# A change to a kernel

A Trainium2 kernel in raw Bass. Each change is traced through the code before it is run; then its result is given, and at the end why.

## The inputs

From the reference program:

~~~python
kernel_name = 'mk_metaformer_d2_conv_nhwc128_r4_4540d4'
~~~

The reference program's inputs, by name, type and shape:

~~~text
x: float32 [16, 24, 24, 32]
L0_conv_Wf: float32 [32, 68]
L0_conv_bf: float32 [68]
L0_conv_k0: float32 [3, 3, 1, 32]
L0_conv_k1: float32 [5, 5, 1, 32]
L0_conv_k2: float32 [7, 7, 1, 32]
L0_conv_Wh: float32 [32, 32]
L0_conv_bh: float32 [32]
L0_conv_gamma: float32 [32]
L0_conv_beta: float32 [32]
L0_conv_Wp: float32 [32, 32]
L0_conv_bp: float32 [32]
L0_ffn_W: float32 [32, 32]
L0_ffn_V: float32 [32, 32]
L0_ffn_gamma: float32 [32]
L0_ffn_beta: float32 [32]
L1_conv_in_w: float32 [128, 32]
L1_conv_conv_w: float32 [64, 4]
L1_conv_conv_b: float32 [64]
L1_conv_x_w: float32 [34, 64]
L1_conv_dt_w: float32 [64, 2]
L1_conv_dt_b: float32 [64]
L1_conv_A_log: float32 [64, 16]
L1_conv_D: float32 [64]
L1_conv_out_w: float32 [32, 64]
L1_ffn_router_w: float32 [32, 8]
L1_ffn_router_b: float32 [8]
L1_ffn_expert_w: float32 [8, 32, 32]
L1_ffn_expert_b: float32 [8, 32]
~~~

## The kernel

This version passes the check below. Parts that the changes do not touch are left out, as marked.

~~~python
import numpy as np
import concourse.bass as bass
from concourse import mybir
from contextlib import ExitStack
B, H, W, C = 16, 24, 24, 32
L = H * W
HALF = L // 2
GROUPS = 4
J = B // GROUPS
N = J * L
LEVELS = 3
KS = [3, 5, 7]
TAP0 = [0, 9, 34]
TAPS = 83
PAD = 3
HP, WP = H + 2 * PAD, W + 2 * PAD
CHUNK = 24
CHUNKS = L // CHUNK
WARM = 16
DI, DS, DC = 64, 16, 4
T2 = B * L
# ... lines 22 to 28 stand in the diff
TI = N // TOK
NT = GROUPS * TI
XT = BANK // 128
BANKS_XT = (TI + XT - 1) // XT
MAIN = [("ident", 128), ("cent", 128), ("msel", 60), ("gavg", 128), ("fw", 128), ("vt", 128),
        ("xwd", 128), ("dtw", 128), ("bcw", 128), ("bsel", 2 * DS), ("inwx", DI), ("inwz", DI),
# ... lines 35 to 41 stand in the diff
    for name, width in fields:
        out[name] = slice(at, at + width)
        at += width
    return out, at
MAIN_AT, MAIN_W = places(MAIN)
FRONT_AT, FRONT_W = places(FRONT)
def build_program(nc, x_in, main_in, front_in, rows_in, experts_in, out):
# ... lines 49 to 51 left out
    with ctx:
        def sb(name, shape, dt=f32):
            return ctx.enter_context(nc.sbuf_tensor(name, shape, dt))[:, :]
        def sem(name):
            return ctx.enter_context(nc.semaphore(name))
        PM = sb("main_params", [128, MAIN_W])
        EWB = sb("experts", [128, GROUPS * EX * C])
        RSEL = sb("row_selectors", [128, 2 * J * 128])
# ... lines 60 to 64 left out
        X = sb("residual", [128, N])
        XN = sb("normed", [128, N])
        RING = sb("ring", [128, 8 * L])
        EPS = sb("eps", [128, 3])
        SM = sb("small", [128, 128])
# ... lines 70 to 73 left out
        BCD = nc.dram_tensor("bc_rows", (B, 2, 2, DS, L), f32, kind="Internal").ap()
        BIG = sb("big", [128, 4 * T2])
        PS = ctx.enter_context(nc.psum_tensor("banks", [128, 8, BANK], f32))
        pos = [0]
        def big(cols):
            v = BIG[:, pos[0]:pos[0] + cols]
            pos[0] += cols
# ... lines 81 to 94 stand in the diff
        YP = big(J * (L + 1)).rearrange("p (j t) -> p j t", j=J)
        ENDS = big(J * CHUNKS).rearrange("p (j c) -> p j c", j=J)
        DIFF = big(J * CHUNKS).rearrange("p (j c) -> p j c", j=J)
        SDIAG = big(128)
        EBF = big(2 * EX * C)
        EBT = big(EX * C).bitcast(bf16)
        pos[0] = 0
        XC = big(T2)
        GZ = big(T2)
        DT = [big(L) for _ in range(3)]
        DDIAG = big(128)
        CT = [big(L) for _ in range(10)]
        BT = [big(L) for _ in range(3)]
        DECAY = [big(L) for _ in range(3)]
        DTX = [big(L) for _ in range(2)]
        SPLIT = [big(L // 2).bitcast(bf16)[0:BR, :] for _ in range(4)]
        STAGE = [big(L)[64:128, :] for _ in range(3)]
        XNR = BIG[:, pos[0]:pos[0] + N]
        TMP = [big(L) for _ in range(2)]
        MORE = [big(L) for _ in range(2)]
        pos[0] = 0
        LG, PR, S1, S2, RST, CNT = (big(NT * EX) for _ in range(6))
        MROW = big(2 * NT)
        PROD = [big(2 * EX * C) for _ in range(6)]
# ... lines 119 to 130 stand in the diff
        Y_PAIR = 3
        POOL_U = (3, 7, 11, 15)
        V_AFTER, BC_AFTER = 1, 9
        AHEAD = 2
        PREPARED = 2
        def par(name):
            return PM[:, MAIN_AT[name]]
        def fpar(name):
            return PF[:, FRONT_AT[name]]
        def pair(p, rows=slice(0, 128)):
            return PS[rows, 2 * p:2 * p + 2, 0:HALF]
        def row(p):
            return PS[:, 2 * p:2 * p + 2, :].rearrange("p a c -> p (a c)")[:, 0:L]
        def img(t, j, rows=slice(0, 128)):
            return t[rows, j * L:(j + 1) * L].rearrange("p (a c) -> p a c", a=2)
        def pair_matmul(p, lhsT, rhs, at, rows=slice(0, 128), start=True, stop=True, again=False):
            for a in range(2):
                last = nc.tensor.matmul(PS[rows, 2 * p + a, 0:HALF], lhsT,
                                        rhs[:, bass.ds(at + a * HALF, HALF)], start=start, stop=stop,
                                        skip_group_check=again)
            return last
        x_loaded = [sem(f"x_loaded{j}") for j in range(J)]
        first_loaded = sem("first_loaded")
        main_loaded, front_loaded = sem("main_loaded"), sem("front_loaded")
        rows_loaded, experts_loaded = sem("rows_loaded"), sem("experts_loaded")
        consts_set = sem("consts_set")
# ... lines 157 to 168 stand in the diff
        wx_mm, wx_set, stats_set, stats_mm = sem("wx_mm"), sem("wx_set"), sem("stats_set"), sem("stats_mm")
        bn_step, var_set, sdev_set, sdiag_set = sem("bn_step"), sem("var_set"), sem("sdev_set"), sem("sdiag_set")
        y_zero, rec_mm, rec_y = sem("y_zero"), sem("rec_mm"), sem("rec_y")
# ... lines 172 to 188 left out
        lg_mm, lg_step, lg_sub, lg_exp, weights_set = (sem("lg_mm"), sem("lg_step"), sem("lg_sub"), sem("lg_exp"),
                                                       sem("weights_set"))
        halved = sem("halved")
# ... lines 192 to 202 stand in the diff
        for n in range(NTILES):
            USERS.append(("tile", n))
            if n // DS + PREPARED < B and n % DS == V_AFTER:
# ... lines 206 to 208 left out
        def place_of(user):
            return USERS.index(user) % 3
        def wait_place(engine, user):
            k = USERS.index(user)
            if k < 3:
                return
            kind, i = USERS[k - 3]
            engine.wait_ge({"tile": scanned, "v": v_set, "bc": low_set}[kind], i + 1)
# ... lines 217 to 219 left out
        def image(t, i):
            return t[:, i * L:(i + 1) * L]
        QUADS = [("conv", 0), ("conv", 1), ("conv", 2), ("rows", 0), ("conv", 3), ("rows", 1),
# ... lines 223 to 237 stand in the diff
                nc.tensor.matmul(PS[:, 6, :], IDLE[:, 0:128], IDLE, start=True, stop=True)
        def ln_pe(pe, n, src, ready):
            for j in range(J + 1):
                if j < J:
                    ready(j)
                    if j >= 2:
                        pe.wait_ge(ln_copy, n * J + j - 1)
                    pair_matmul(j % 2, par("cent"), src, j * L).then_inc(ln_cent, 1)
                if j == 1:
                    ready(J)
                if j >= 1:
                    i = j - 1
                    pe.wait_ge(ln_sq, n * J + i + 1)
                    for a in range(2):
                        r0 = GROUPS * (2 * i + a)
                        last = nc.tensor.matmul(PS[0:32, 7, 0:HALF], par("msel")[:, 28 - r0:60 - r0],
                                                SQ[i % 2][:, a * HALF:(a + 1) * HALF],
                                                start=r0 == 0, stop=r0 == 28)
                    last.then_inc(ln_var, 1)
            keep_warm(10)
            pe.wait_ge(ln_rstd, n + 1)
            if n == 0:
                pe.wait_ge(rows_loaded, 16)
                pe.wait_ge(consts_set, 8)
            for j in range(J):
                if j == 3:
                    pe.wait_ge(ln_out, n * J + 1)
                for a in range(2):
                    r = 2 * j + a
                    last = nc.tensor.matmul(PS[:, 2 * BACK_PAIR[j] + a, 0:HALF], RSEL[:, r * 128:(r + 1) * 128],
                                            STD, start=True, stop=True)
                last.then_inc(ln_back, 1)
        def bring_table(function, i):
            nc.scalar.activation(SPARE[:, i:i + 1], EPS[:, 0:1], function)
        def ln_act(act, n, eps, dst):
            bring_table(ACT.Sqrt, n)
            for j in range(J):
# ... lines 275 to 277 left out
                nc.scalar.activation(SQ[j % 2], dst[:, j * L:(j + 1) * L], ACT.Square).then_inc(ln_sq, 1)
            act.wait_ge(ln_var, n * J + J)
            nc.scalar.activation(STD[0:32, :], PS[0:32, 7, 0:HALF], ACT.Sqrt, bias=EPS[0:32, eps:eps + 1]).then_inc(ln_std, 1)
        def ln_dve(dve, n, dst):
            for j in range(J):
                dve.wait_ge(ln_cent, n * J + j + 1)
                nc.vector.tensor_copy(img(dst, j), pair(j % 2)).then_inc(ln_copy, 1)
# ... lines 285 to 287 left out
            for j in range(J):
                dve.wait_ge(ln_back, n * J + j + 1)
                nc.vector.tensor_tensor(img(dst, j), img(dst, j), pair(BACK_PAIR[j]), ALU.mult).then_inc(ln_out, 1)
# ... lines 291 to 300 left out
        def add_experts(dve, u):
            i, h = u // 2, u % 2
            dve.wait_ge(ex_prod, u + 1)
            nc.vector.tensor_reduce(YT4[:, 2 * h:2 * h + 2, i, :],
                                    PROD[u % 6].rearrange("p (t e c) -> p t c e", t=2, e=EX),
                                    AX.X, ALU.add).then_inc(ex_sum, 1)
        def finish_tiles(dve, m):
# ... lines 308 to 310 left out
            here = YT4[:, :, i0:i1, :].rearrange("p g i c -> p i g c")
            res = PS[:, m % 2, 0:(i1 - i0) * 128].rearrange("p (i g c) -> p i g c", g=GROUPS, c=C)
            nc.vector.tensor_tensor(here, here, res, ALU.add).then_inc(yt_set, 1)
        block = ctx.enter_context(nc.Block())
        @block.sync
        def _(sp):
            sp.dma_start(X[:, 0:L], x_in[:, 0:L]).then_inc(x_loaded[0], 16)
            first = MAIN_AT["msel"].stop
            sp.dma_start(PM[:, 0:first], main_in[:, 0:first]).then_inc(first_loaded, 16)
# ... lines 320 to 326 left out
            def spread_row(dst, b, w, s, loaded):
                for d in range(2):
                    sp.dma_start(dst[d * DI:(d + 1) * DI, :],
                                 BCD[b, w, d, s].unsqueeze(0).to_broadcast([DI, L])).then_inc(loaded, 16)
# ... lines 331 to 346 left out
            out_v = out.rearrange("(g p i) c -> p g (i c)", g=GROUPS, p=TOK)
            yt_v = YT.rearrange("p (g r) -> p g r", g=GROUPS)
            for m in range(0, BANKS_XT, 2):
                here = slice(XT * m * C, min(XT * (m + 2), TI) * C)
                sp.wait_ge(yt_set, min(m + 2, BANKS_XT))
                sp.dma_start(out_v[:, :, here], yt_v[:, :, here]).then_inc(stored, 16)
            sp.wait_ge(stored, 16 * ((BANKS_XT + 1) // 2))
        @block.gpsimd
        def _(pool):
            pool.dma_start(PF, front_in).then_inc(front_loaded, 16)
# ... lines 357 to 389 stand in the diff
            def step_sizes(b):
                pool.wait_ge(sp_set, b + 1)
                nc.gpsimd.tensor_tensor(DT[b % 3], DT[b % 3], TMP[b % 2], ALU.add).then_inc(dt_set, 1)
                pool.wait_ge(dt_set, b + 1)
                pool.wait_ge(xc_set, 2 * (b // GROUPS + 1))
# ... lines 395 to 397 left out
                nc.gpsimd.tensor_tensor(DTX[b % 2], DT[b % 3], image(XC, b), ALU.mult).then_inc(dtx_set, 1)
            def inputs_on_pool(n):
                m = POOL_TILES.index(n)
# ... lines 401 to 403 left out
                nc.gpsimd.tensor_tensor(SLOT[n % SLOTS], BT[m % 3], DTX[n // DS % 2], ALU.mult).then_inc(u_pool, 1)
            def weigh(n):
# ... lines 406 to 408 left out
                nc.gpsimd.tensor_tensor(slot, slot, CT[n % 10], ALU.mult).then_inc(weighted, 1)
# ... lines 410 to 417 left out
            for k, u in enumerate(POOL_SUMS):
# ... lines 419 to 421 left out
                for n, width in enumerate((4 * C, 2 * C)):
                    nc.gpsimd.tensor_tensor(halves[:, :, 0:width], halves[:, :, 0:width], halves[:, :, width:2 * width],
                                            ALU.add).then_inc(halved, 1)
                    pool.wait_ge(halved, 2 * k + n + 1)
                nc.gpsimd.tensor_tensor(YT4[:, 2 * h:2 * h + 2, i, :], halves[:, :, 0:C], halves[:, :, C:2 * C],
                                        ALU.add).then_inc(ex_sum_pool, 1)
        @block.scalar
        def _(act):
            act.wait_ge(consts_set, 4)
# ... lines 431 to 491 stand in the diff
                act.wait_ge(wx_mm, j + 1)
                nc.scalar.activation(img(WX, j), pair(j), ACT.Copy).then_inc(wx_set, 1)
            act.wait_ge(var_set, 1)
            nc.scalar.activation(SDEV, VAR, ACT.Sqrt, bias=EPS[:, 2:3]).then_inc(sdev_set, 1)
            bring_table(ACT.Sigmoid, 5)
            act.wait_ge(sdiag_set, 1)
            def recur(k):
                return nc.scalar.activation(YP[:, :, k + 1:k + 2 + CHUNK * (CHUNKS - 1):CHUNK],
                                            PS[:, k % 2, 0:J * CHUNKS].rearrange("p (j c) -> p j c", j=J),
                                            ACT.Sigmoid, bias=BBIAS)
            for q, k in enumerate(REC_STEPS):
# ... lines 503 to 512 left out
                        act.wait_ge(slow_mm, p * CHUNK + (k + 1))
                        recur(k).then_inc(slow_y, 1)
                act.wait_ge(slow_y, (CHUNKS - 2) * CHUNK + 1)
# ... lines 516 to 523 stand in the diff
                act.wait_ge(v_mm, b + 1)
                if b >= 3:
                    act.wait_ge(dtx_set, b - 2)
                nc.scalar.activation(img(DT[b % 3], 0), pair(p), ACT.Identity, bias=par("dtb")).then_inc(v_set, 1)
            def stage_rows(b, p):
# ... lines 529 to 531 left out
                nc.scalar.activation(img(STAGE[b % 3], 0, slice(0, 64)), pair(p, slice(64, 128)), ACT.Copy).then_inc(staged, 1)
                if b >= 4:
                    act.wait_ge(u_dve, (b - 3) * (DS - len(POOL_U)))
                nc.scalar.activation(img(SPLIT[b % 4], 0, slice(0, 96)), pair(p, slice(0, 96)), ACT.Copy).then_inc(high_set, 1)
            def middle(b, p):
                act.wait_ge(rest_mm, b + 1)
                nc.scalar.activation(img(SPLIT[b % 4], 0, slice(0, 64)), pair(p, slice(0, 64)), ACT.Copy).then_inc(middle_set, 1)
            def low(b, p):
                act.wait_ge(last_mm, b + 1)
                nc.scalar.activation(img(SPLIT[b % 4], 0, slice(0, 32)), pair(p, slice(0, 32)), ACT.Copy).then_inc(low_set, 1)
            def conv_out(u):
                act.wait_ge(conv_mm, u + 1)
                nc.scalar.activation(four(XC, u // 2, u % 2), quad(QUAD_OF[("conv", u)]), ACT.Silu, bias=par("convb")).then_inc(xc_set, 1)
            def z_out(u):
                act.wait_ge(z_mm, u + 1)
                nc.scalar.activation(four(GZ, u // 2, u % 2), quad(QUAD_OF[("z", u)]), ACT.Silu).then_inc(z_set, 1)
# ... lines 548 to 560 left out
            def softplus(b, step):
# ... lines 562 to 567 left out
                elif step == 1:
                    act.wait_ge(sp_step, 3 * b + 1)
                    nc.scalar.activation(TMP[b % 2], TMP[b % 2], ACT.Exp, scale=-1.0).then_inc(sp_step, 1)
                elif step == 2:
                    nc.scalar.activation(dt, dt, ACT.Relu).then_inc(sp_step, 1)
                else:
                    act.wait_ge(sp_step, 3 * b + 3)
                    nc.scalar.activation(TMP[b % 2], TMP[b % 2], ACT.Ln, bias=1.0).then_inc(sp_set, 1)
            for step in range(4):
                softplus(0, step)
            nc.scalar.activation(AEXP, par("alog"), ACT.Exp).then_inc(aexp_set, 1)
            def decay(n):
# ... lines 580 to 590 left out
                nc.scalar.activation(out, DT[b % 3], ACT.Exp, scale=ANEG[:, s:s + 1]).then_inc(decay_set, 1)
# ... lines 592 to 607 left out
            ln_act(act, 4, 2, XN)
# ... lines 609 to 611 left out
        def _(dve):
            nc.vector.memset(IDLE, 0.0).then_inc(consts_set, 1)
            for i, eps in enumerate((1e-6, 1e-3, 1e-5)):
                nc.vector.memset(EPS[:, i:i + 1], eps).then_inc(consts_set, 1)
            for rows in (slice(32, 64), slice(64, 128)):
                nc.vector.memset(RSEL[rows, :], 0.0).then_inc(consts_set, 1)
# ... lines 618 to 676 stand in the diff
            nc.vector.tensor_tensor(BPG, PS[:, 7, 0:1], fpar("bp"), ALU.add).then_inc(bp_set, 1)
            dve.wait_ge(bp_set, 1)
            for j in range(J):
                dve.wait_ge(proj_mm, j + 1)
                nc.vector.scalar_tensor_tensor(out=img(X, j), in0=pair(j), scalar=BPG, in1=img(X, j),
                                               op0=ALU.add, op1=ALU.add).then_inc(x1_set, 1)
            ln_dve(dve, 2, XN)
            nc.vector.memset(YP[:, :, 0:1], 0.0).then_inc(y_zero, 1)
            nc.vector.memset(YP[:, :, CHUNK - WARM:L:CHUNK], 0.0).then_inc(y_zero, 1)
            for i in range(2 * J):
                dve.wait_ge(wx_set, i // 2 + 1)
                nc.vector.bn_stats(STATS[:, 6 * i:6 * i + 6], WX[:, i * HALF:(i + 1) * HALF]).then_inc(stats_set, 1)
# ... lines 689 to 707 left out
            nc.vector.tensor_scalar(SDIAG, par("ident"), BSCALE, None, ALU.mult).then_inc(sdiag_set, 1)
# ... lines 709 to 722 left out
            nc.vector.tensor_tensor(XCW.rearrange("p (k d) -> p k d", k=DC), par("convw").rearrange("p (k d) -> p k d", k=DC),
                                    par("inwx").unsqueeze(1).to_broadcast([128, DC, DI]), ALU.mult).then_inc(xcw_set, 1)
            nc.vector.tensor_copy(SEL.rearrange("p (k c) -> p k c", c=DI),
                                  par("bsel")[0:BR, :].unsqueeze(2).to_broadcast([BR, 2 * DS, DI])).then_inc(sel_set, 1)
            nc.vector.tensor_scalar(NEGI[:, :], par("ident")[0:BR, 0:BR], -1.0, None, ALU.mult).then_inc(sel_set, 1)
            nc.vector.tensor_scalar(DDIAG, par("ident"), par("dvec"), None, ALU.mult).then_inc(sel_set, 1)
            dve.wait_ge(wdt_mm, 1)
            nc.vector.tensor_copy(WDT[:, :], PS[:, 3, 0:128]).then_inc(wdt_set, 1)
# ... lines 731 to 738 left out
            nc.vector.tensor_scalar(FLAG[0:1, 0:1], PS[0:1, 2, 0:1], 1.0, None, ALU.min).then_inc(flag_set, 1)
            for j in range(J):
                dve.wait_ge(rec_done, 1)
                nc.vector.tensor_tensor(X[:, j * L:(j + 1) * L], X[:, j * L:(j + 1) * L], YP[:, j, 1:L + 1],
                                        ALU.add).then_inc(x2_set, 1)
# ... lines 744 to 777 left out
            for j in range(J):
                for d in range(2):
# ... lines 780 to 783 left out
                    nc.vector.tensor_tensor(img(X, j), pair(p), img(X, j), ALU.add).then_inc(x3_set if d else x3_part, 1)
# ... lines 785 to 823 left out
            nc.vector.tensor_tensor(t3(PR), t3(S1), over(m), ALU.mult).then_inc(weights_set, 1)
            dve.wait_ge(weights_set, 1)
            for u in range(2 * TI):
# ... lines 827 to 832 left out
                nc.vector.tensor_tensor(PROD[u % 6].rearrange("p (t e c) -> p t e c", t=2, e=EX),
                                        PS[:, 2 + u % 6, :].rearrange("p (t e c) -> p t e c", t=2, e=EX),
                                        wts, ALU.mult).then_inc(ex_prod, 1)
# ... lines 836 to 842 left out
        def _(pe):
            def each(semaphore):
                return lambda j: pe.wait_ge(semaphore, min(j + 1, J))
            pe.wait_ge(consts_set, 1)
            keep_warm(12)
            pe.wait_ge(first_loaded, 16)
            ln_pe(pe, 0, X, lambda j: pe.wait_ge(x_loaded[j], 16) if j < J else None)
# ... lines 850 to 886 stand in the diff
            pe.wait_ge(bp_set, 1)
            for j in range(J):
                pair_matmul(j, WPG, XN, j * L).then_inc(proj_mm, 1)
            ln_pe(pe, 2, X, each(x1_set))
            pe.wait_ge(ln_out, 2 * J + J)
            for j in range(J):
                pair_matmul(j, par("fw"), XN, j * L).then_inc(wx_mm, 1)
            pe.wait_ge(wx_set, J)
            keep_warm(12)
            pe.wait_ge(bn_step, 3)
            nc.tensor.matmul(PS[:, 7, 0:2], par("gavg"), MEX, start=True, stop=True).then_inc(stats_mm, 1)
            nc.tensor.matmul(PS[:, 3, 0:128], par("xwd")[0:4, :], par("dtw")[0:4, :], start=True, stop=True).then_inc(wdt_mm, 1)
# ... lines 899 to 917 left out
            nc.tensor.matmul(PS[0:1, 2, 0:1], NDIFF, par("ones"), start=True, stop=True).then_inc(count_mm, 1)
# ... lines 919 to 930 left out
            def conv_unit(u):
                q, j, a = QUAD_OF[("conv", u)], u // 2, u % 2
                for k in reversed(range(DC)):
                    first = max(a * HALF, DC - 1 - k)
                    rhs = slice(j * L + first - (DC - 1) + k, j * L + (a + 1) * HALF - (DC - 1) + k)
                    for d, src in enumerate((XN, XNR)):
                        for g in range(GROUPS):
                            c = slice(C * g, C * (g + 1))
                            last = nc.tensor.matmul(PS[d * DI:(d + 1) * DI, 4 * q + g, first - a * HALF:HALF],
                                                    XCW[c, k * DI:(k + 1) * DI], src[c, rhs],
                                                    start=k == DC - 1, stop=k == 0)
                last.then_inc(conv_mm, 1)
            def z_unit(u):
                q, at = QUAD_OF[("z", u)], u * HALF
                for d, src in enumerate((XN, XNR)):
                    for g in range(GROUPS):
                        c = slice(C * g, C * (g + 1))
                        last = nc.tensor.matmul(PS[d * DI:(d + 1) * DI, 4 * q + g, 0:HALF], par("inwz")[c, :],
                                                src[c, at:at + HALF], start=True, stop=True)
                last.then_inc(z_mm, 1)
            def v_rows(b, p):
                pair_matmul(p, WDT, XC, b * L).then_inc(v_mm, 1)
# ... lines 953 to 962 left out
            for k, user in enumerate(QUADS):
                if k >= 2:
                    kind, i = QUADS[k - 2]
                    pe.wait_ge({"conv": xc_set, "z": z_set, "rows": low_set}[kind], i + 1)
                kind, i = user
# ... lines 968 to 1018 left out
            for j in range(J):
# ... lines 1020 to 1022 left out
                for d in range(2):
                    p, r = 2 * (j % 2) + d, slice(d * DI, (d + 1) * DI)
                    for a in range(2):
                        for g in range(GROUPS):
# ... lines 1027 to 1029 left out
                            last = nc.tensor.matmul(PS[C * g:C * (g + 1), 2 * p + a, 0:HALF], par("outw")[r, :],
                                                    y[:, a * HALF:(a + 1) * HALF], start=True, stop=True)
                    last.then_inc(out_mm, 1)
            ln_pe(pe, 4, X, lambda j: pe.wait_ge(x3_set, max(J - 1, min(j + 1, J))))
            pe.wait_ge(ln_out, 4 * J + J)
            for i in range(TI):
                last = nc.tensor.matmul(PS[:, i // (TI // 2), i % (TI // 2) * GROUPS * EX:(i % (TI // 2) + 1) * GROUPS * EX],
                                        tokens(XN, i), par("rw"), start=True, stop=True)
            last.then_inc(lg_mm, 1)
# ... lines 1039 to 1041 left out
            for i in range(TI):
                if i % XT == 0:
# ... lines 1044 to 1046 left out
                    for k in range(i, min(i + XT, TI)):
                        last = nc.tensor.matmul(PS[:, m % 2, (k - i) * 128:(k - i + 1) * 128], tokens(X, k),
                                                par("ident"), start=True, stop=True)
                    last.then_inc(xt_mm, 1)
                for h in range(2):
# ... lines 1052 to 1056 left out
                    nc.tensor.matmul(PS[:, 2 + u % 6, :], ONB, EBS, start=False, stop=True).then_inc(ex_mm, 1)
def lay_out(inputs):
# ... lines 1059 to 1067 left out
    def down(w, times=GROUPS):
        return np.tile(w.reshape(w.shape[0], -1), (times, 1))
    main, front = np.zeros((128, MAIN_W), f), np.zeros((128, FRONT_W), f)
    def put(name, w):
        where = MAIN_AT if name in MAIN_AT else FRONT_AT
        (main if name in MAIN_AT else front)[0:w.shape[0], where[name]] = w
    eye, one = np.eye(128, dtype=f), blocks(np.full((C, C), 1.0 / C, f))
# ... lines 1075 to 1080 left out
    rows = np.zeros((2 * J, GROUPS, 2 * J, GROUPS, C), f)
    for r in range(2 * J):
        for g in range(GROUPS):
            rows[r, g, r, g, :] = 1.0
    rows = rows.reshape(32, 2 * J * 128)
    put("gavg", np.tile(np.eye(C, dtype=f) / GROUPS, (GROUPS, GROUPS)))
    put("ones", np.ones((128, 1), f))
    wf, bf = a["L0_conv_Wf"], a["L0_conv_bf"]
    put("wq", blocks(wf[:, 0:C]))
    put("wctx", blocks(wf[:, C:2 * C]))
    for l in range(LEVELS + 1):
        put(f"wg{l}", blocks(np.tile(wf[:, 2 * C + l:2 * C + l + 1], (1, C))))
    put("bq", down(bf[0:C]))
    put("bctx", down(bf[C:2 * C]))
# ... lines 1095 to 1100 stand in the diff
    put("fw", blocks(a["L0_ffn_W"].T))
    put("vt", blocks(a["L0_ffn_V"].T))
    put("fgam", down(a["L0_ffn_gamma"]))
    put("fbet", down(a["L0_ffn_beta"]))
    iw, xw = a["L1_conv_in_w"], a["L1_conv_x_w"]
    put("inwx", np.tile(iw[0:DI].T, (GROUPS, 1)))
    put("inwz", np.tile(iw[DI:].T, (GROUPS, 1)))
    put("convw", np.tile(a["L1_conv_conv_w"].T.reshape(1, DC * DI), (128, 1)))
    put("xwd", blocks(xw[0:DR], 2))
    put("dtw", blocks(a["L1_conv_dt_w"].T, 2))
    bcw = np.zeros((2, DI, 4, 2, DS), f)
    for d in range(2):
        for part in range(4):
# ... lines 1114 to 1127 left out
    put("rb", np.tile(a["L1_ffn_router_b"].reshape(1, EX), (128, 1)))
# ... lines 1129 to 1143 left out
~~~

## The check

Each version is built for the chip and then run in the instruction-level simulator with its race detector on. The run must end, and the outputs must be finite and agree with the reference within bounds. A version can fail by a data race, a semaphore race, a deadlock, NaN or inf, wrong values, a read of memory that it has not written, or a refusal by the build. The simulator fills memory that was never written with NaN and refuses most reads of bytes that still belong to an earlier tile.

## Change 1, to the kernel above

~~~diff
--- before.py
+++ after.py
@@ -22,7 +22,6 @@
 DR = 2
 NTILES = B * DS
 BR = 3 * 2 * DS
-POOL_ROWS = [18, 18, H]
 EX = 8
 BANK = 512
 TOK = 128
@@ -35,7 +34,7 @@
         ("convw", DC * DI), ("outw", 32), ("rw", GROUPS * EX), ("rb", EX), ("eb", 2 * EX * C),
         ("convb", 1), ("dvec", 1), ("dtb", 1), ("alog", DS), ("fgam", 1), ("fbet", 1), ("ones", 1)]
 FRONT = [("wctx", 128), ("wq", 128), ("wg0", 128), ("wg1", 128), ("wg2", 128), ("wg3", 128),
-         ("wh", 128), ("wp", 128), ("taps", TAPS), ("bctx", 1), ("bq", 1), ("bg", 4), ("bh", 1),
+         ("wh", 128), ("wp", 128), ("unit", C), ("taps", TAPS), ("bctx", 1), ("bq", 1), ("bg", 4), ("bh", 1),
          ("gamma", 1), ("beta", 1), ("bp", 1)]
 def places(fields):
     at, out = 0, {}
@@ -81,14 +80,14 @@
             assert pos[0] <= 4 * T2
             return v
         PF = big(FRONT_W)
-        DIAG = big(TAPS * 128)
+        DIAG = big(TAPS * C)
         CP = [big(J * HP * WP).rearrange("p (j h w) -> p j h w", j=J, h=HP) for _ in range(2)]
+        XNT = big(N)
         QS = big(N)
-        GS = [big(N) for _ in range(LEVELS + 1)]
-        ACC = big(2 * L)
-        ALLC = big(N)
+        GLOBAL = big(N)
+        ALLC, ALLT = big(N), big(N)
         MT = big(N)
-        XO = MT
+        XO = big(N)
         WPG = big(128)
         pos[0] = 0
         WX = big(N)
@@ -119,12 +118,10 @@
         YT = big(NT * C)
         assert pos[0] <= T2
         SQ = [RING[:, i * L:(i + 1) * L] for i in range(2)]
-        POOL_ACC = RING[:, 2 * L:3 * L]
-        PROD3 = [RING[:, (5 + i) * L:(6 + i) * L] for i in range(3)]
         SLOT = [RING[:, i * L:(i + 1) * L] for i in range(8)] + MORE
         SLOTS = len(SLOT)
         AEXP, ANEG = SM[:, 0:DS], SM[:, DS:2 * DS]
-        GSUM, GGLOB, BPG = SM[:, 32:37], SM[:, 40:44], SM[:, 44:45]
+        GSUM, GTOTAL, GGLOB, BPG = SM[:, 32:40], SM[:, 40:44], SM[:, 44:48], SM[:, 50:51]
         MV, MEX, MEXT = SM[:, 48:50], SM[:, 52:54], SM[:, 54:56]
         MSQ, VAR, SDEV, RSD, BSCALE, MS, BBIAS, NDIFF = (SM[:, 56 + i:57 + i] for i in range(8))
         STATS, SPARE = SM[:, 64:64 + 48], SM[:, 112:128]
@@ -157,12 +154,11 @@
         ln_cent, ln_copy, ln_sq, ln_var = sem("ln_cent"), sem("ln_copy"), sem("ln_sq"), sem("ln_var")
         ln_std, ln_rstd, ln_back, ln_out = sem("ln_std"), sem("ln_rstd"), sem("ln_back"), sem("ln_out")
         pads_zero, diag_made = sem("pads_zero"), sem("diag_made")
-        ctx_mm, ctx_set, lin_mm, lin_set = sem("ctx_mm"), sem("ctx_set"), sem("lin_mm"), sem("lin_set")
-        tap_dve, tap_pe, gelu_set = sem("tap_dve"), sem("tap_pe"), sem("gelu_set")
-        diag2_made, prod_set, tap_pool = sem("diag2_made"), sem("prod_set"), sem("tap_pool")
-        gated_dve, gated_pool, ctx_sum_dve = sem("gated_dve"), sem("gated_pool"), sem("ctx_sum_dve")
-        gated, ctx_sum = sem("gated"), sem("ctx_sum")
-        glob_set, glob_added = sem("glob_set"), sem("glob_added")
+        ctx_mm, ctx_act, ctx_dve = sem("ctx_mm"), sem("ctx_act"), sem("ctx_dve")
+        tap_mm, gelu_set, lin_mm, lin_act, gated = (sem("tap_mm"), sem("gelu_set"), sem("lin_mm"), sem("lin_act"),
+                                                    sem("gated"))
+        half_added, total_set, glob_set, glob_added = (sem("half_added"), sem("total_set"), sem("glob_set"),
+                                                       sem("glob_added"))
         mod_mm, xo_set = sem("mod_mm"), sem("xo_set")
         wpg_set, bp_mm, bp_set = sem("wpg_set"), sem("bp_mm"), sem("bp_set")
         proj_mm, x1_set = sem("proj_mm"), sem("x1_set")
@@ -192,11 +188,15 @@
         ex_sum_pool = sem("ex_sum_pool")
         eb_step, eb_set, ex_mm, ex_prod, ex_sum = sem("eb_step"), sem("eb_set"), sem("ex_mm"), sem("ex_prod"), sem("ex_sum")
         xt_mm, yt_set, stored = sem("xt_mm"), sem("yt_set"), sem("stored")
-        DVE_PIECES = [(0, 0, H), (1, 0, H)]
-        PE_UNITS = [(2, POOL_ROWS[0], H - POOL_ROWS[0], 2), (3, 0, H // 2, 0), (3, H // 2, H // 2, 1)]
-        NP = 5
-        LINEAR_AFTER = [[], list(range(3, 20, 5)), list(range(1, 48, 3))]
-        GELU_OF = [[1, 2, 4, 5], [1, 2, 4, 5], [1, 2, 3, 4]]
+        LINEAR = [("turn", 0), ("turn", 1), ("q", 0), ("q", 1), ("global", 0), ("global", 1),
+                  ("gate0", 0), ("gate0", 1), ("gate1", 0), ("gate1", 1), ("gate2", 0), ("gate2", 1)]
+        LIN_ACT = [u for u in LINEAR if u[0] in ("turn", "q", "global")]
+        LIN_DVE = [u for u in LINEAR if u not in LIN_ACT]
+        LINEAR_AFTER = {(1, 0): {1 + 4 * i: LINEAR[i] for i in range(6)},
+                        (2, 0): {1 + 6 * i: LINEAR[6 + i] for i in range(4)},
+                        (2, 1): {24: LINEAR[10], 40: LINEAR[11]}}
+        def gelus(l, a):
+            return 2 * l + a if l < 2 else 4 + GROUPS * a
         POOL_TILES = [n for n in range(NTILES) if n % DS in POOL_U]
         DVE_TILES = [n for n in range(NTILES) if n % DS not in POOL_U]
         USERS = []
@@ -223,15 +223,14 @@
                  ("conv", 4), ("conv", 5), ("conv", 6), ("conv", 7)] + [("z", u) for u in range(2 * J)]
         QUAD_OF = {user: k % 2 for k, user in enumerate(QUADS)}
         REC_STEPS = list(range(CHUNK - WARM, CHUNK)) + 2 * list(range(CHUNK))
-        def inside(cp, j, r0=0, rows=H):
-            return cp[:, j, PAD + r0:PAD + r0 + rows, PAD:PAD + W]
-        def window(cp, l, tap, j, r0, rows):
-            dy, dx = tap // KS[l] - KS[l] // 2, tap % KS[l] - KS[l] // 2
-            return cp[:, j, PAD + r0 + dy:PAD + r0 + dy + rows, PAD + dx:PAD + dx + W]
-        def adds(l, t=0):
-            return TAP0[l] - l + max(t - 1, 0)
-        def rows_of(t, j, r0=0, rows=H):
-            return t[:, j * L + r0 * W:j * L + (r0 + rows) * W].rearrange("p (h w) -> p h w", w=W)
+        def half_of(t, a):
+            return t.rearrange("p (b h w) -> p b h w", b=GROUPS, w=W)[:, :, a * H // 2:(a + 1) * H // 2, :]
+        def inside(cp, a):
+            return cp[:, :, PAD + a * H // 2:PAD + (a + 1) * H // 2, PAD:PAD + W]
+        def quad(q):
+            return PS[:, 4 * q:4 * q + 4, 0:HALF]
+        def quad_rows(q):
+            return quad(q).rearrange("p b (h w) -> p b h w", w=W)
         BACK_PAIR = (2, 0, 1, 2)
         def keep_warm(times):
             for _ in range(times):
@@ -357,33 +356,13 @@
             pool.dma_start(RSEL[0:32, :], rows_in).then_inc(rows_loaded, 16)
             for cp in CP:
                 nc.gpsimd.memset(cp, 0.0).then_inc(pads_zero, 1)
-            pool.wait_ge(first_loaded, 16)
             pool.wait_ge(front_loaded, 16)
-            for t in range(TAP0[2]):
-                nc.gpsimd.tensor_scalar(DIAG[:, t * 128:(t + 1) * 128], par("ident"),
-                                        fpar("taps")[:, t:t + 1], None, ALU.mult).then_inc(diag_made, 1)
-            def add_taps(l):
-                for t in range(1, KS[l] ** 2):
-                    pool.wait_ge(prod_set, TAP0[l] + t + 1)
-                    if t >= 2:
-                        pool.wait_ge(tap_pool, adds(l, t))
-                    nc.gpsimd.tensor_tensor(POOL_ACC[:, 0:POOL_ROWS[l] * W], POOL_ACC[:, 0:POOL_ROWS[l] * W],
-                                            PROD3[(TAP0[l] + t) % 3][:, 0:POOL_ROWS[l] * W], ALU.add).then_inc(tap_pool, 1)
-            add_taps(0)
-            add_taps(1)
-            add_taps(2)
-            j = J - 1
-            total, part = ALLC[:, j * L:(j + 1) * L], MT[:, j * L:(j + 1) * L]
-            for l in (1, 2):
-                pool.wait_ge(lin_set, (l + 1) * J)
-                pool.wait_ge(gelu_set, NP * l + GELU_OF[l][j])
-                if l == 2:
-                    pool.wait_ge(ctx_sum, 1)
-                nc.gpsimd.tensor_tensor(rows_of(MT, j), inside(CP[(l + 1) % 2], j), rows_of(GS[l], j),
-                                        ALU.mult).then_inc(gated_pool, 1)
-                pool.wait_ge(gated, J)
-                pool.wait_ge(gated_pool, l)
-                nc.gpsimd.tensor_tensor(total, total, part, ALU.add).then_inc(ctx_sum, 1)
+            for l in range(LEVELS):
+                taps = slice(TAP0[l], TAP0[l] + KS[l] ** 2)
+                nc.gpsimd.tensor_tensor(DIAG.rearrange("p (t c) -> p t c", c=C)[:, taps, :],
+                                        fpar("unit").unsqueeze(1).to_broadcast([128, KS[l] ** 2, C]),
+                                        fpar("taps")[:, taps].unsqueeze(2).to_broadcast([128, KS[l] ** 2, C]),
+                                        ALU.mult).then_inc(diag_made, 1)
             for j in range(J):
                 pool.wait_ge(ln_out, 3 * J + j + 1)
                 nc.gpsimd.tensor_copy(XNR[:, j * L:(j + 1) * L], XN[:, j * L:(j + 1) * L][:, ::-1]).then_inc(turned, 1)
@@ -431,61 +410,32 @@
             ln_act(act, 0, 0, XN)
             act.wait_ge(front_loaded, 16)
             act.wait_ge(pads_zero, 2)
-            for j in range(J):
-                act.wait_ge(ctx_mm, j + 1)
-                for a in range(2):
-                    last = nc.scalar.activation(inside(CP[0], j, a * H // 2, H // 2),
-                                                PS[:, 2 * (j % 2) + a, 0:HALF].rearrange("p (h w) -> p h w", w=W),
-                                                ACT.Identity, bias=fpar("bctx"))
-                last.then_inc(ctx_set, 1)
-            def linear(i):
-                m, j = i // J, i % J
-                act.wait_ge(lin_mm, i + 1)
-                dst = (GS[0], GS[1], GS[2], QS, GS[3])[m]
-                bias = fpar("bq") if m == 3 else fpar("bg")[:, min(m, 3):min(m, 3) + 1]
-                nc.scalar.activation(img(dst, j), pair(2 + i % 2), ACT.Identity, bias=bias).then_inc(lin_set, 1)
+            act.wait_ge(ctx_mm, 1)
+            nc.scalar.activation(inside(CP[0], 0), quad_rows(0), ACT.Identity, bias=fpar("bctx")).then_inc(ctx_act, 1)
             bring_table(ACT.Gelu, 8)
+            def linear_out(u):
+                kind, a = u
+                act.wait_ge(lin_mm, LINEAR.index(u) + 1)
+                dst = {"turn": XNT, "q": QS, "global": GLOBAL}[kind]
+                bias = {"turn": 0.0, "q": fpar("bq"), "global": fpar("bg")[:, LEVELS:LEVELS + 1]}[kind]
+                nc.scalar.activation(half_of(dst, a), quad_rows(1), ACT.Identity, bias=bias).then_inc(lin_act, 1)
             for l in range(LEVELS):
                 dst = CP[(l + 1) % 2]
-                if l == 0:
-                    act.wait_ge(ctx_set, 3)
-                else:
-                    act.wait_ge(gelu_set, NP * l)
-                for t in range(KS[l] ** 2):
-                    n = TAP0[l] + t
-                    if t >= 1 and adds(l, t) >= 3:
-                        act.wait_ge(tap_pool, adds(l, t - 2) if t >= 3 else adds(l, 0))
-                    prod = POOL_ACC if t == 0 else PROD3[n % 3]
-                    nc.scalar.activation(rows_of(prod, 0, 0, POOL_ROWS[l]), window(CP[l % 2], l, t, 2, 0, POOL_ROWS[l]),
-                                         ACT.Identity, scale=fpar("taps")[:, n:n + 1]).then_inc(prod_set, 1)
-                    if l == 1:
-                        for m in range(2 * t, min(2 * t + 2, KS[2] ** 2)):
-                            nc.scalar.activation(DIAG[:, (TAP0[2] + m) * 128:(TAP0[2] + m + 1) * 128], par("ident"),
-                                                 ACT.Identity, scale=fpar("taps")[:, TAP0[2] + m:TAP0[2] + m + 1]
-                                                 ).then_inc(diag2_made, 1)
-                    if t in LINEAR_AFTER[l]:
-                        linear(LINEAR_AFTER[l].index(t) + (J if l == 2 else 0))
-                if l == 2:
-                    act.wait_ge(gated, J)
-                for i, (j, r0, rows) in enumerate(DVE_PIECES):
-                    act.wait_ge(tap_dve, 2 * (TAP0[l] + KS[l] ** 2 - 1) + i + 1)
-                    acc = ACC[:, j * L:j * L + rows * W].rearrange("p (h w) -> p h w", w=W)
-                    nc.scalar.activation(inside(dst, j, r0, rows), acc, ACT.Gelu,
-                                         accum_out=GSUM[:, i:i + 1] if l == 2 else None).then_inc(gelu_set, 1)
-                act.wait_ge(tap_pool, adds(l + 1) if l + 1 < LEVELS else TAPS - LEVELS)
-                nc.scalar.activation(inside(dst, 2, 0, POOL_ROWS[l]), rows_of(POOL_ACC, 0, 0, POOL_ROWS[l]),
-                                     ACT.Gelu, accum_out=GSUM[:, 2:3] if l == 2 else None).then_inc(gelu_set, 1)
-                if l < 2:
-                    act.wait_ge(tap_pe, 2 * l + 1)
-                    j, r0, rows, bank = PE_UNITS[0]
-                    nc.scalar.activation(inside(dst, j, r0, rows), PS[:, bank, 0:rows * W].rearrange("p (h w) -> p h w", w=W),
-                                         ACT.Gelu).then_inc(gelu_set, 1)
-                act.wait_ge(tap_pe, min(2 * l + 2, 5))
-                nc.scalar.activation(inside(dst, 3).rearrange("p (a h) w -> p a h w", a=2),
-                                     pair(0).rearrange("p a (h w) -> p a h w", w=W),
-                                     ACT.Gelu, accum_out=GSUM[:, 3:4] if l == 2 else None).then_inc(gelu_set, 1)
-            act.wait_ge(gelu_set, NP * LEVELS - 1)
-            nc.scalar.activation(GGLOB, GSUM[:, 0:4], ACT.Gelu, scale=1.0 / L).then_inc(glob_set, 1)
+                for a in range(2):
+                    if (l, a) == (1, 0):
+                        for u in LIN_ACT:
+                            linear_out(u)
+                    act.wait_ge(tap_mm, 2 * l + a + 1)
+                    if l < 2:
+                        nc.scalar.activation(inside(dst, a), quad_rows(a), ACT.Gelu).then_inc(gelu_set, 1)
+                        continue
+                    act.wait_ge(gated, 2)
+                    for i in range(GROUPS):
+                        k = GROUPS * a + i
+                        nc.scalar.activation(inside(dst, a)[:, i], quad_rows(a)[:, i], ACT.Gelu,
+                                             accum_out=GSUM[:, k:k + 1]).then_inc(gelu_set, 1)
+            act.wait_ge(total_set, 1)
+            nc.scalar.activation(GGLOB, GTOTAL, ACT.Gelu, scale=1.0 / L).then_inc(glob_set, 1)
             ln_act(act, 1, 1, XN)
             ln_act(act, 2, 2, XN)
             for j in range(J):
@@ -516,8 +466,6 @@
             act.sem_inc(rec_done, 1)
             ln_act(act, 3, 0, XN)
             bring_table(ACT.Silu, 6)
-            def quad(q):
-                return PS[:, 4 * q:4 * q + 4, 0:HALF]
             def four(t, j, a):
                 return t[:, j * N // J * GROUPS:(j + 1) * N // J * GROUPS].rearrange("p (g c) -> p g c", g=GROUPS)[:, :, a * HALF:(a + 1) * HALF]
             def step_inputs(b, p):
@@ -618,59 +566,36 @@
                 nc.vector.memset(STD[rows, :], 0.0).then_inc(consts_set, 1)
             ln_dve(dve, 0, XN)
             dve.wait_ge(front_loaded, 16)
-            for l in range(LEVELS):
-                src = CP[l % 2]
-                if l == 2:
-                    dve.wait_ge(lin_set, J)
-                    dve.wait_ge(gelu_set, NP)
-                    for j in range(J):
-                        nc.vector.tensor_tensor(rows_of(ALLC, j), inside(CP[1], j), rows_of(GS[0], j),
-                                                ALU.mult).then_inc(gated, 1)
-                for t in range(KS[l] ** 2):
-                    for i, (j, r0, rows) in enumerate(DVE_PIECES):
-                        if t == 0 and l == 0:
-                            dve.wait_ge(ctx_set, j + 1)
-                        elif t == 0:
-                            dve.wait_ge(gelu_set, NP * (l - 1) + GELU_OF[l - 1][j])
-                        n = 2 * (TAP0[l] + t) + i
-                        acc = ACC[:, j * L:j * L + rows * W].rearrange("p (h w) -> p h w", w=W)
-                        win = window(src, l, t, j, r0, rows)
-                        tap = fpar("taps")[:, TAP0[l] + t:TAP0[l] + t + 1]
-                        if t == 0:
-                            nc.vector.tensor_scalar(acc, win, tap, None, ALU.mult).then_inc(tap_dve, 1)
-                        else:
-                            dve.wait_ge(tap_dve, n - 1)
-                            nc.vector.scalar_tensor_tensor(out=acc, in0=win, scalar=tap, in1=acc, op0=ALU.mult,
-                                                           op1=ALU.add).then_inc(tap_dve, 1)
-            dve.wait_ge(lin_set, 2 * J)
-            dve.wait_ge(gelu_set, 2 * NP)
-            dve.wait_ge(gated, J)
-            def gate(l, j, n):
-                total = ALLC[:, j * L:(j + 1) * L]
-                nc.vector.tensor_tensor(rows_of(MT, j), inside(CP[(l + 1) % 2], j), rows_of(GS[l], j),
-                                        ALU.mult).then_inc(gated_dve, 1)
-                dve.wait_ge(gated_dve, n)
-                nc.vector.tensor_tensor(total, total, MT[:, j * L:(j + 1) * L], ALU.add).then_inc(ctx_sum_dve, 1)
-            for j in range(J - 1):
-                gate(1, j, j + 1)
-            dve.wait_ge(lin_set, 3 * J)
-            for j in range(J - 1):
-                dve.wait_ge(gelu_set, NP * 2 + GELU_OF[2][j])
-                dve.wait_ge(ctx_sum_dve, j + 1)
-                gate(2, j, J + j)
+            dve.wait_ge(pads_zero, 2)
+            dve.wait_ge(ctx_mm, 2)
+            nc.vector.tensor_scalar(inside(CP[0], 1), quad_rows(1), fpar("bctx"), None, ALU.add).then_inc(ctx_dve, 1)
+            def gate(l, a, q, dst):
+                dve.wait_ge(lin_mm, LINEAR.index((f"gate{l}", a)) + 1)
+                dve.wait_ge(gelu_set, gelus(l, a) + (1 if l < 2 else GROUPS))
+                nc.vector.scalar_tensor_tensor(out=half_of(dst, a), in0=quad_rows(q), scalar=fpar("bg")[:, l:l + 1],
+                                               in1=inside(CP[(l + 1) % 2], a), op0=ALU.add, op1=ALU.mult).then_inc(gated, 1)
+            for l, dst in ((0, ALLC), (1, ALLT)):
+                for a in range(2):
+                    gate(l, a, 1, dst)
             nc.vector.tensor_scalar(WPG, fpar("wp"), fpar("gamma"), None, ALU.mult).then_inc(wpg_set, 1)
+            gate(2, 0, 0, MT)
+            dve.wait_ge(gated, 5)
+            nc.vector.tensor_tensor(half_of(ALLC, 0), half_of(ALLC, 0), half_of(MT, 0), ALU.add).then_inc(half_added, 1)
+            dve.wait_ge(gelu_set, 4 + 2 * GROUPS)
+            nc.vector.tensor_tensor(GTOTAL, GSUM[:, 0:GROUPS], GSUM[:, GROUPS:2 * GROUPS], ALU.add).then_inc(total_set, 1)
+            gate(2, 1, 0, MT)
+            dve.wait_ge(gated, 6)
+            nc.vector.tensor_tensor(half_of(ALLC, 1), half_of(ALLC, 1), half_of(MT, 1), ALU.add).then_inc(half_added, 1)
             dve.wait_ge(glob_set, 1)
-            dve.wait_ge(lin_set, 5 * J)
-            dve.wait_ge(ctx_sum_dve, 2 * (J - 1))
-            for j in range(J):
-                if j == J - 1:
-                    dve.wait_ge(ctx_sum, 2)
+            dve.wait_ge(lin_act, len(LIN_ACT))
+            dve.wait_ge(half_added, 2)
+            for j in range(J):
                 here = slice(j * L, (j + 1) * L)
-                nc.vector.scalar_tensor_tensor(out=ALLC[:, here], in0=GS[LEVELS][:, here], scalar=GGLOB[:, j:j + 1],
+                nc.vector.scalar_tensor_tensor(out=ALLC[:, here], in0=GLOBAL[:, here], scalar=GGLOB[:, j:j + 1],
                                                in1=ALLC[:, here], op0=ALU.mult, op1=ALU.add).then_inc(glob_added, 1)
             for j in range(J):
                 dve.wait_ge(mod_mm, j + 1)
-                nc.vector.scalar_tensor_tensor(out=img(XO, j), in0=pair(j), scalar=fpar("bh"), in1=img(QS, j),
+                nc.vector.scalar_tensor_tensor(out=img(XO, j), in0=PS[:, j::J, 0:HALF], scalar=fpar("bh"), in1=img(QS, j),
                                                op0=ALU.add, op1=ALU.mult).then_inc(xo_set, 1)
             ln_dve(dve, 1, XN)
             dve.wait_ge(bp_mm, 1)
@@ -850,37 +775,69 @@
             pe.wait_ge(front_loaded, 16)
             pe.wait_ge(main_loaded, 16)
             pe.wait_ge(ln_out, J)
-            for j in range(J):
-                if j >= 2:
-                    pe.wait_ge(ctx_set, j - 1)
-                pair_matmul(j % 2, fpar("wctx"), XN, j * L).then_inc(ctx_mm, 1)
-            def linear(i):
-                if i >= 2:
-                    pe.wait_ge(lin_set, i - 1)
-                pair_matmul(2 + i % 2, fpar(["wg0", "wg1", "wg2", "wq", "wg3"][i // J]), XN, i % J * L).then_inc(lin_mm, 1)
-            pe.wait_ge(ctx_set, J)
+            def strips(q, weights, src, start, stop):
+                for r in range(GROUPS):
+                    rows = slice(C * r, C * (r + 1))
+                    for c in range(GROUPS):
+                        last = nc.tensor.matmul(PS[C * c:C * (c + 1), 4 * q + r, 0:HALF], weights(r)[rows, :], src(rows, c),
+                                                start=start, stop=stop)
+                return last
+            def own(w):
+                return lambda r: w[:, C * r:C * (r + 1)]
+            def plain(t, a):
+                return lambda rows, c: t[rows, c * L + a * HALF:c * L + (a + 1) * HALF]
+            for a in range(2):
+                strips(a, own(fpar("wctx")), plain(XN, a), True, True).then_inc(ctx_mm, 1)
+            def linear(u, q):
+                kind, a = u
+                k = LINEAR.index(u)
+                src = XN if kind in ("turn", "gate1") else XNT
+                if src is XNT:
+                    pe.wait_ge(lin_act, 2)
+                if k >= 1:
+                    before = LINEAR[k - 1]
+                    if before in LIN_ACT:
+                        pe.wait_ge(lin_act, LIN_ACT.index(before) + 1)
+                    else:
+                        pe.wait_ge(gated, LIN_DVE.index(before) + 1)
+                w = {"turn": par("ident"), "q": fpar("wq"), "global": fpar("wg3"), "gate0": fpar("wg0"),
+                     "gate1": fpar("wg1"), "gate2": fpar("wg2")}[kind]
+                strips(q, own(w), plain(src, a), True, True).then_inc(lin_mm, 1)
+            pe.wait_ge(ctx_act, 1)
+            pe.wait_ge(ctx_dve, 1)
             for l in range(LEVELS):
+                src, taps = CP[l % 2], KS[l] ** 2
+                pe.wait_ge(diag_made, l + 1)
                 if l >= 1:
-                    pe.wait_ge(gelu_set, NP * l)
-                taps = KS[l] ** 2
-                for t in range(taps):
-                    if l < 2:
-                        pe.wait_ge(diag_made, TAP0[l] + t + 1)
-                    else:
-                        pe.wait_ge(diag2_made, t + 1)
-                    for j, r0, rows, bank in PE_UNITS[0 if l < 2 else 1:]:
-                        last = nc.tensor.matmul(PS[:, bank, 0:rows * W], DIAG[:, (TAP0[l] + t) * 128:(TAP0[l] + t + 1) * 128],
-                                                window(CP[l % 2], l, t, j, r0, rows), start=t == 0, stop=t == taps - 1)
-                        if t == taps - 1 and bank != 0:
-                            last.then_inc(tap_pe, 1)
-                    if t in LINEAR_AFTER[l]:
-                        linear(LINEAR_AFTER[l].index(t) + (J if l == 2 else 0))
-            pe.wait_ge(lin_set, 5 * J)
-            keep_warm(12)
+                    pe.wait_ge(gelu_set, 2 * l)
+                for a in range(2):
+                    if (l, a) == (1, 1):
+                        pe.wait_ge(lin_act, len(LIN_ACT))
+                    if (l, a) == (2, 1):
+                        pe.wait_ge(gated, 4)
+                    for t in range(taps):
+                        n = TAP0[l] + t
+                        dy, dx = t // KS[l] - KS[l] // 2, t % KS[l] - KS[l] // 2
+                        r0, c0 = PAD + a * H // 2 + dy, PAD + dx
+                        last = strips(a, lambda r: DIAG[:, n * C:(n + 1) * C],
+                                      lambda rows, c: src[rows, c, r0:r0 + H // 2, c0:c0 + W], t == 0, t == taps - 1)
+                        u = LINEAR_AFTER.get((l, a), {}).get(t)
+                        if u is not None:
+                            if u == ("gate2", 0):
+                                pe.wait_ge(gelu_set, 4 + GROUPS)
+                            linear(u, 1 - a)
+                    last.then_inc(tap_mm, 1)
+            pe.wait_ge(gelu_set, 4 + 2 * GROUPS)
+            pe.wait_ge(gated, 6)
+            for a in range(2):
+                strips(a, own(fpar("wh")), plain(ALLT, a), True, False)
             for j in range(J):
                 pe.wait_ge(glob_added, j + 1)
-                pair_matmul(j, fpar("wh"), ALLC, j * L).then_inc(mod_mm, 1)
-            ln_pe(pe, 1, XO, each(xo_set))
+                for a in range(2):
+                    last = nc.tensor.matmul(PS[:, 4 * a + j, 0:HALF], fpar("wh"),
+                                            ALLC[:, j * L + a * HALF:j * L + (a + 1) * HALF], start=False, stop=True)
+                last.then_inc(mod_mm, 1)
+            ln_pe(pe, 1, XO, lambda j: pe.wait_ge(xo_set, 2 if j == 0 else J))
             pe.wait_ge(ln_out, 1 * J + J)
             nc.tensor.matmul(PS[:, 7, 0:1], fpar("wp"), fpar("beta"), start=True, stop=True).then_inc(bp_mm, 1)
             pe.wait_ge(wpg_set, 1)
@@ -1095,6 +1052,7 @@
     put("bg", np.tile(bf[2 * C:].reshape(1, -1), (128, 1)))
     put("wh", blocks(a["L0_conv_Wh"]))
     put("wp", blocks(a["L0_conv_Wp"]))
+    put("unit", np.tile(np.eye(C, dtype=f), (GROUPS, 1)))
     put("taps", np.concatenate([down(a[f"L0_conv_k{l}"].reshape(-1, C).T) for l in range(LEVELS)], 1))
     for name, key in (("bh", "bh"), ("gamma", "gamma"), ("beta", "beta"), ("bp", "bp")):
         put(name, down(a["L0_conv_" + key]))
~~~

### Trace

1. The hunks, in order.
- `POOL_ROWS` goes. `FRONT` gains `("unit", C)`.
- `DIAG` shrinks to `TAPS * C`. `XNT`, `GLOBAL` and `ALLT` are new, `XO` leaves `MT`, and `GS` and `ACC` go.
- `POOL_ACC` and `PROD3` in `RING` go. `GSUM`, `GTOTAL`, `GGLOB` and `BPG` move in `SM`.
- The front semaphores are renamed, among them `tap_mm`, `lin_act`, `gated`, `half_added` and `total_set`.
- `LINEAR`, `LIN_ACT`, `LIN_DVE` and `gelus` are new, and `LINEAR_AFTER` is redefined.
- `half_of`, `inside`, `quad` and `quad_rows` are new; quad 0 is banks 0-3 and quad 1 is banks 4-7.
- GpSimd builds all of `DIAG` in three instructions and adds no taps.
- ScalarE does context half 0, six linear halves and the Gelus. Its local `quad` moves outward.
- VectorE does context half 1, the gates, the sums and `GTOTAL`.
- TensorE uses `strips`, sixteen 32x32 products, for context, linears, taps and part of `wh`.
- `lay_out` puts `unit`.

2. Space. `FRONT_W` is 1024+32+83+10 = 1149. `DIAG` is 2656, `CP` 7200, seven `N` buffers 16128 and `WPG` 128. The total is 27261 of 36864 columns, so the assertion holds. In `SM`, 32:40, 40:44, 44:48 and column 50 miss `MV` at 48:50 and `MEX` at 52:54.

3. Layout. `strips` writes `PS[C * c:C * (c + 1), 4 * q + r, 0:HALF]` from rows of group r and image c. Each call therefore exchanges group and image.
- Context (`CP[0]`) is turned, level 0 (`CP[1]`) is original, level 1 (`CP[0]`) turned, level 2 (`CP[1]`) original.
- Does each gate match? Gate 0 and gate 2 read `XNT`, giving original. Gate 1 reads `XN`, giving turned. `q` and `global` read `XNT`, giving original.
- `ALLT` holds gate 1 turned, and `strips` with `wh` turns it back into bank 4a+image, the bank where `ALLC` is then added. The layouts agree.

4. Weights. `own(w)(r)[rows, :]` is diagonal block r of a `blocks` matrix. `DIAG[p, t*32+c]` is `unit[p,c] * taps[p,t]`, with `unit` the 32-wide identity repeated by group, so each row block is the tap's diagonal. The last slice is 34:83. GpSimd waits `front_loaded` before reading both; `ident` is no longer read there, so dropping `first_loaded` costs nothing.

5. PSUM tiles. Could two row tiles meet in a bank? Row tile r writes only bank 4q+r, and c selects the quadrant. The Trainium skill's PSUM page says `first_mm` clears its bank for the written quadrants alone, so sixteen tap groups stay apart. A linear between taps goes to the other quad. For `wh`, `start=True, stop=False` strips cover all four quadrants of each bank at columns 0:288; the full product with `start=False` then adds on set bits. TensorE keeps these in order.

6. Context and level 0. `pe.wait_ge(ln_out, J)` frees the norm's banks. ScalarE takes quad 0 after `ctx_mm` 1 and VectorE quad 1 after 2; both wait `pads_zero` 2. TensorE waits `ctx_act` and `ctx_dve`, so halo rows of both halves exist. Tap groups raise `tap_mm` to 1 and 2; Gelus raise `gelu_set` to 1 and 2.

7. Level 1, half 0, after `gelu_set` 2. Taps use quad 0; linears fall at t = 1, 5, 9, 13, 17, 21 of 25, in quad 1.
- `turn,0` needs no earlier linear. `turn,1` waits `lin_act` 1. `q,0` waits 2, so both halves of `XNT` exist. `global,1` waits 5.
- ScalarE runs all six `linear_out` calls before waiting `tap_mm` 3. Is there a cycle? TensorE needs only `lin_act`, which those calls supply, and `tap_mm` 3 comes later. None.
- The Gelu overwrites `CP[0]` half 0; its level 0 readers ended at `tap_mm` 2.
- Half 1 waits `lin_act` 6 before reusing quad 1.

8. Level 2, half 0, after `gelu_set` 4. Linears at t = 1, 7, 13, 19 use quad 1: gate 0 twice, gate 1 twice. Each after the first waits for the previous gate, `gated` 1, 2, 3. VectorE's gates wait `gelu_set` 1, 2, 3, 4 and so read finished halves. Does the level 2 Gelu overwrite `CP[1]` too early? `act.wait_ge(gated, 2)` holds it until gate 0 has read both halves, and level 1 taps ended at `tap_mm` 4. Four Gelus take `gelu_set` to 8.

9. Level 2, half 1. `pe.wait_ge(gated, 4)` frees quad 1. At t = 24 `pe.wait_ge(gelu_set, 4 + GROUPS)` is 8, so quad 0 is read out. `gate2,0` raises `lin_mm` to 11; VectorE raises `gated` to 5. At t = 40 `gate2,1` waits 5 and writes quad 0 again. `tap_mm` 6 follows t = 48, and `gelu_set` reaches 12.

10. Tail. VectorE waits `gated` 5, adds `ALLC` half 0, waits 12 and makes `GTOTAL` from columns 0:4 and 4:8, both indexed by image. Its last gate needs `lin_mm` 12, which precedes `tap_mm` 6. ScalarE makes `GGLOB` after `total_set`. `half_added` 2, `lin_act` 6 and `glob_set` cover the reads of `ALLC`, `GLOBAL` and `GGLOB`. TensorE waits `gelu_set` 12 and `gated` 6 before overwriting either quad. No cycle appears.

11. `PS[:, j::J, 0:HALF]` is banks j and j+4, the two halves of image j. While VectorE reads these, TensorE writes other banks. `ln_pe(1)` writes banks 0 and 1 after `xo_set` 2, when images 0 and 1 are read, and everything else after `xo_set` 4. `SQ` in `RING` has no other front user left.

12. Operand legality. Each VectorE gate takes one PSUM tensor and one SBUF tensor; GpSimd touches SBUF only. Is the shape of `scalar_tensor_tensor` allowed? `inside(...)` has free steps 900, 30 and 1, three dims that do not merge; `half_of` and `quad_rows` merge to two. The printed uses of this instruction before had at most two free dims, while `tensor_tensor` takes three in `PROD`. The skill's scalar-operand page says the three-3-D-pattern layout has no immediates, which makes room for a scalar doubtful; it does not give the layout of this instruction. No printed line closes this, so it stays as a refusal risk. The ScalarE Gelu over three free dims has a printed precedent in the removed `p a h w` form.

13. Completion. `tap_mm` rides the last strip. The TensorE page says matmuls finish in program order even across tiles, so one increment covers all sixteen. `last` is not replaced by a linear, since none falls on the final tap.

14. Weighing. Layouts, banks and waits all close. The riskiest new access is the level 2 Gelu over `CP[1]`, closed by `act.wait_ge(gated, 2)`. What remains is the three-dim operand of the gates, possible but unproven. The forecast is a pass.

Verdict before the run: it passes the check (chance of passing: 73 in 100).

### Result

The version was refused by the build.

~~~text
AssertionError: scalar_tensor_tensor: in1 lowers to [[36864, 128], [900, 4], [30, 12], [1, 24]], which has 3 free dimensions of more than one element; the compiler back end takes at most two besides the partition dimension (contiguous dimensions merge: slice or rearrange the operand so that they do, or issue one scalar_tensor_tensor per outer index) (the compiler back end: "ScalarTensorTensor instruction requires 2D or 3D inputs")
  line 1099, in kernel: build_program(nc, *args, out)
  line 559, in build_program: @block.vector
  line 579, in _: gate(l, a, 1, dst)
  line 575, in gate: nc.vector.scalar_tensor_tensor(out=half_of(dst, a), in0=quad_rows(q), scalar=fpar("bg")[:, l:l + 1],
~~~

## Trying a fix

Step 12 found this fault. The message's in1 is `inside(CP[(l + 1) % 2], a)` in `gate(0, 0, 1, ALLC)`: [900, 4], [30, 12] and [1, 24] cannot merge, against a limit of two free dimensions. One instruction per image removes the outer one; no other printed use needs it.

~~~diff
--- before.py
+++ after.py
@@ -573,6 +573,10 @@
                 dve.wait_ge(lin_mm, LINEAR.index((f"gate{l}", a)) + 1)
                 dve.wait_ge(gelu_set, gelus(l, a) + (1 if l < 2 else GROUPS))
-                nc.vector.scalar_tensor_tensor(out=half_of(dst, a), in0=quad_rows(q), scalar=fpar("bg")[:, l:l + 1],
-                                               in1=inside(CP[(l + 1) % 2], a), op0=ALU.add, op1=ALU.mult).then_inc(gated, 1)
+                for i in range(GROUPS):
+                    last = nc.vector.scalar_tensor_tensor(out=half_of(dst, a)[:, i], in0=quad_rows(q)[:, i],
+                                                          scalar=fpar("bg")[:, l:l + 1],
+                                                          in1=inside(CP[(l + 1) % 2], a)[:, i],
+                                                          op0=ALU.add, op1=ALU.mult)
+                last.then_inc(gated, 1)
             for l, dst in ((0, ALLC), (1, ALLT)):
                 for a in range(2):
~~~

With the image index fixed, in1 keeps [30, 12] and [1, 24], while in0 and the output merge to one run of 288. VectorE is in order, so the increment on the fourth instruction covers all four and every `gated` count stays 1 to 6. The TensorE block had not yet been built, so it may hide a fault, above all the `wh` group begun by strips and finished by full products. A pass is likelier. Chance of passing: 77 in 100.

The patched version passed the check.

The run confirms the patch, though not on a chip: four instructions per gate are accepted, and one increment on the fourth satisfies the race detector. It cures the fault for the check. All twelve rows and all four images are still gated, the counts of `gated` keep their meaning, and each waiter gets the same half as before. Nothing of the change is given up except the single instruction per gate. The `wh` group feared in the forecast also passes.

## Why change 1 failed

The deciding rule comes from the message: `scalar_tensor_tensor` takes at most two free dimensions of more than one element, counted after contiguous ones merge. A row of 24 does not fill its padded step of 30, and twelve such rows do not reach the next image. Before the change this instruction read the padded buffer through `window(src, l, t, j, r0, rows)`, one image at a time, so the image dimension never arose.

On a chip. The build refuses this version, so no program exists and nothing reaches a chip.

The trace in hindsight. Step 12 found the place, left it as "a refusal risk", and step 14 forecast a pass with the question open.

The printed evidence gave the three-dim form no support. The removed code gave this instruction one image at a time, and the removed gates, which were `tensor_tensor`, also took `inside(CP[(l + 1) % 2], j)` per image. The three-dim precedents cited were a `tensor_tensor` and a ScalarE activation, which are other instructions. Nor do their printed operands keep three dims: `PROD` and its PSUM operand merge to one (`wts` is not printed), and in the removed `p a h w` form 12 rows of 30 fill the step of 360, so that operand merges to two. The step's hint about three 3-D patterns settles nothing, since it does not establish this instruction's layout; the message's "2D or 3D inputs" counts the partition.

Step 13 is right that `last` is not replaced by a linear, but its reason is loose: the code never assigns `last` in the tap loop from `linear`, at any tap. Step 1 misdescribes some names, without effect on the verdict: `inside` and `gated` existed before the change, `GSUM` only widens in place, and `GTOTAL` is new. The patched version bears out what steps 5 and 11 say of the banks, as far as the check tests it.

To carry over. For a VectorE `scalar_tensor_tensor`, count each operand's free dims of more than one element after contiguous ones merge; more than two is refused, whatever other instructions accept. Merging per-image calls into one over a padded buffer is one way to exceed the limit.
